# Completion semaphores for the stack sends in the attention front, split by buffer half

A Trainium2 kernel in raw Bass, reviewed for correctness before it was run.

## The reference

~~~python
import numpy as np
import jax
import jax.numpy as jnp
def _softmax(x, axis=-1):
    return jax.nn.softmax(x, axis=axis)
def _gelu(x):
    return jax.nn.gelu(x, approximate=True)
def _silu(x):
    return jax.nn.silu(x)
def _sigmoid(x):
    return jax.nn.sigmoid(x)
def _layernorm(x, axis=-1, eps=1e-05):
    m = jnp.mean(x, axis=axis, keepdims=True)
    v = jnp.var(x, axis=axis, keepdims=True)
    return (x - m) / jnp.sqrt(v + eps)
def _scatter_add(tgt, idx, src, axis=0):
    return tgt.at[idx].add(src)
def _segment_sum(src, seg, n):
    return jax.ops.segment_sum(src, seg, n)
kernel_name = 'mk_hybrid_d1_jaxref_r8_0f6c97'
def setup_inputs(seed: int=0):
    np.random.seed(seed)
    _w = jnp.asarray
    def _L0_attn_a_setup():
        import jax, jax.numpy as jnp
        import numpy as np
        B, N, D = (4, 512, 128)
        H, DH = (16, 64)
        DFF = 512
        M = 64
        EPS_KERN = 1e-06
        EPS_LN = 1e-06
        def _softmax_kernel_feats(data, proj, is_query):
            dn = 1.0 / jnp.sqrt(jnp.sqrt(jnp.float32(data.shape[-1])))
            ratio = 1.0 / jnp.sqrt(jnp.float32(proj.shape[0]))
            data_dash = jnp.einsum('bnhd,md->bnhm', data * dn, proj)
            diag = jnp.sum(jnp.square(data), axis=-1, keepdims=True) * (dn * dn) / 2.0
            if is_query:
                mx = jnp.max(data_dash, axis=-1, keepdims=True)
            else:
                mx = jnp.max(data_dash)
            return ratio * (jnp.exp(data_dash - diag - mx) + EPS_KERN)
        def _layernorm(x, g, b):
            mu = jnp.mean(x, axis=-1, keepdims=True)
            var = jnp.mean(jnp.square(x - mu), axis=-1, keepdims=True)
            return (x - mu) * jax.lax.rsqrt(var + EPS_LN) * g + b
        def _encoder_forward(x, Wq, Wk, Wv, Wo, proj, W1, b1, W2, b2, ln1_g, ln1_b, ln2_g, ln2_b):
            q = jnp.einsum('bnd,dhk->bnhk', x, Wq)
            k = jnp.einsum('bnd,dhk->bnhk', x, Wk)
            v = jnp.einsum('bnd,dhk->bnhk', x, Wv)
            qf = _softmax_kernel_feats(q, proj, True)
            kf = _softmax_kernel_feats(k, proj, False)
            kv = jnp.einsum('bnhm,bnhd->bhmd', kf, v)
            num = jnp.einsum('bnhm,bhmd->bnhd', qf, kv)
            den = jnp.einsum('bnhm,bhm->bnh', qf, jnp.sum(kf, axis=1))
            attn = num / den[..., None]
            attn_out = jnp.einsum('bnhd,hdo->bno', attn, Wo)
            out1 = _layernorm(x + attn_out, ln1_g, ln1_b)
            h = jax.nn.elu(out1 @ W1 + b1)
            ffn_out = h @ W2 + b2
            return _layernorm(out1 + ffn_out, ln2_g, ln2_b)
        key = jax.random.key(seed)
        ks = jax.random.split(key, 12)
        s = 0.02
        inp = {'x': jax.random.normal(ks[0], (B, N, D), jnp.float32), 'Wq': jax.random.normal(ks[1], (D, H, DH), jnp.float32) * s, 'Wk': jax.random.normal(ks[2], (D, H, DH), jnp.float32) * s, 'Wv': jax.random.normal(ks[3], (D, H, DH), jnp.float32) * s, 'Wo': jax.random.normal(ks[4], (H, DH, D), jnp.float32) * s, 'proj': jax.random.normal(ks[5], (M, DH), jnp.float32), 'W1': jax.random.normal(ks[6], (D, DFF), jnp.float32) * s, 'b1': jnp.zeros((DFF,), jnp.float32), 'W2': jax.random.normal(ks[7], (DFF, D), jnp.float32) * s, 'b2': jnp.zeros((D,), jnp.float32), 'ln1_g': jnp.ones((D,), jnp.float32), 'ln1_b': jnp.zeros((D,), jnp.float32), 'ln2_g': jnp.ones((D,), jnp.float32), 'ln2_b': jnp.zeros((D,), jnp.float32)}
        return inp
    _L0_attn_a_in = _L0_attn_a_setup()
    def _L0_attn_b_setup():
        import jax, jax.numpy as jnp
        import numpy as np
        D_MODEL = 128
        NUM_HEADS = 16
        HEAD_DIM = D_MODEL // NUM_HEADS
        MAX_SEQ_LEN = 256
        def _rope_tables(seq_len, head_dim):
            inv_freq = 1.0 / 10000.0 ** (jnp.arange(0, head_dim, 2, dtype=jnp.float32) / head_dim)
            pos = jnp.arange(seq_len, dtype=jnp.float32)
            freqs = jnp.einsum('i,j->ij', pos, inv_freq)
            return (jnp.cos(freqs), jnp.sin(freqs))
        def _apply_rope(x, cos_half, sin_half):
            x_even = x[..., ::2]
            x_odd = x[..., 1::2]
            rot_even = x_even * cos_half - x_odd * sin_half
            rot_odd = x_even * sin_half + x_odd * cos_half
            return jnp.stack([rot_even, rot_odd], axis=-1).reshape(x.shape)
        key = jax.random.key(seed)
        ks = jax.random.split(key, 9)
        B, S = (2, 256)
        glorot = lambda k: jax.random.normal(k, (D_MODEL, D_MODEL), dtype=jnp.float32) * (1.0 / np.sqrt(D_MODEL))
        return {'x': jax.random.normal(ks[0], (B, S, D_MODEL), dtype=jnp.float32), 'wq': glorot(ks[1]), 'bq': jnp.zeros((D_MODEL,), jnp.float32), 'wk': glorot(ks[2]), 'bk': jnp.zeros((D_MODEL,), jnp.float32), 'wv': glorot(ks[3]), 'bv': jnp.zeros((D_MODEL,), jnp.float32), 'wo': glorot(ks[4]), 'bo': jnp.zeros((D_MODEL,), jnp.float32)}
    _L0_attn_b_in = _L0_attn_b_setup()
    def _L0_ffn_setup():
        import jax, jax.numpy as jnp
        import numpy as np
        B, S, D, H, E, F, K = (2, 128, 128, 16, 8, 512, 2)
        EPS = 1e-05
        def _layernorm(x, g, b):
            mu = jnp.mean(x, axis=-1, keepdims=True)
            var = jnp.mean(jnp.square(x - mu), axis=-1, keepdims=True)
            return (x - mu) * jax.lax.rsqrt(var + EPS) * g + b
        key = jax.random.key(seed)
        ks = jax.random.split(key, 12)
        w = lambda k, shape: jax.random.normal(k, shape, dtype=jnp.float32) * 0.02
        return {'x': jax.random.normal(ks[0], (B, S, D), dtype=jnp.float32), 'ln1_g': jnp.ones((D,), jnp.float32), 'ln1_b': jnp.zeros((D,), jnp.float32), 'ln2_g': jnp.ones((D,), jnp.float32), 'ln2_b': jnp.zeros((D,), jnp.float32), 'Wq': w(ks[1], (D, D)), 'Wk': w(ks[2], (D, D)), 'Wv': w(ks[3], (D, D)), 'Wo': w(ks[4], (D, D)), 'Wg': w(ks[5], (D, E)), 'W1': w(ks[6], (E, D, F)), 'b1': jnp.zeros((E, F), jnp.float32), 'W2': w(ks[7], (E, F, D)), 'b2': jnp.zeros((E, D), jnp.float32)}
    _L0_ffn_in = _L0_ffn_setup()
    _d = {'L0_attn_a_x': _L0_attn_a_in['x'], 'L0_attn_a_Wq': _L0_attn_a_in['Wq'], 'L0_attn_a_Wk': _L0_attn_a_in['Wk'], 'L0_attn_a_Wv': _L0_attn_a_in['Wv'], 'L0_attn_a_Wo': _L0_attn_a_in['Wo'], 'L0_attn_a_proj': _L0_attn_a_in['proj'], 'L0_attn_a_W1': _L0_attn_a_in['W1'], 'L0_attn_a_b1': _L0_attn_a_in['b1'], 'L0_attn_a_W2': _L0_attn_a_in['W2'], 'L0_attn_a_b2': _L0_attn_a_in['b2'], 'L0_attn_a_ln1_g': _L0_attn_a_in['ln1_g'], 'L0_attn_a_ln1_b': _L0_attn_a_in['ln1_b'], 'L0_attn_a_ln2_g': _L0_attn_a_in['ln2_g'], 'L0_attn_a_ln2_b': _L0_attn_a_in['ln2_b'], 'L0_attn_b_wq': _L0_attn_b_in['wq'], 'L0_attn_b_bq': _L0_attn_b_in['bq'], 'L0_attn_b_wk': _L0_attn_b_in['wk'], 'L0_attn_b_bk': _L0_attn_b_in['bk'], 'L0_attn_b_wv': _L0_attn_b_in['wv'], 'L0_attn_b_bv': _L0_attn_b_in['bv'], 'L0_attn_b_wo': _L0_attn_b_in['wo'], 'L0_attn_b_bo': _L0_attn_b_in['bo'], 'L0_ffn_ln1_g': _L0_ffn_in['ln1_g'], 'L0_ffn_ln1_b': _L0_ffn_in['ln1_b'], 'L0_ffn_ln2_g': _L0_ffn_in['ln2_g'], 'L0_ffn_ln2_b': _L0_ffn_in['ln2_b'], 'L0_ffn_Wq': _L0_ffn_in['Wq'], 'L0_ffn_Wk': _L0_ffn_in['Wk'], 'L0_ffn_Wv': _L0_ffn_in['Wv'], 'L0_ffn_Wo': _L0_ffn_in['Wo'], 'L0_ffn_Wg': _L0_ffn_in['Wg'], 'L0_ffn_W1': _L0_ffn_in['W1'], 'L0_ffn_b1': _L0_ffn_in['b1'], 'L0_ffn_W2': _L0_ffn_in['W2'], 'L0_ffn_b2': _L0_ffn_in['b2']}
    _x0 = _d['L0_attn_a_x']
    _d['L0_attn_a_x'] = jax.random.normal(jax.random.fold_in(jax.random.key(seed), 1), (8, 512, 128), dtype=_x0.dtype)
    del _x0
    return _d
def reference(L0_attn_a_x, L0_attn_a_Wq, L0_attn_a_Wk, L0_attn_a_Wv, L0_attn_a_Wo, L0_attn_a_proj, L0_attn_a_W1, L0_attn_a_b1, L0_attn_a_W2, L0_attn_a_b2, L0_attn_a_ln1_g, L0_attn_a_ln1_b, L0_attn_a_ln2_g, L0_attn_a_ln2_b, L0_attn_b_wq, L0_attn_b_bq, L0_attn_b_wk, L0_attn_b_bk, L0_attn_b_wv, L0_attn_b_bv, L0_attn_b_wo, L0_attn_b_bo, L0_ffn_ln1_g, L0_ffn_ln1_b, L0_ffn_ln2_g, L0_ffn_ln2_b, L0_ffn_Wq, L0_ffn_Wk, L0_ffn_Wv, L0_ffn_Wo, L0_ffn_Wg, L0_ffn_W1, L0_ffn_b1, L0_ffn_W2, L0_ffn_b2):
    def _L0_attn_a_ref(x, Wq, Wk, Wv, Wo, proj, W1, b1, W2, b2, ln1_g, ln1_b, ln2_g, ln2_b):
        import jax, jax.numpy as jnp
        import numpy as np
        B, N, D = (4, 512, 128)
        H, DH = (16, 64)
        DFF = 512
        M = 64
        EPS_KERN = 1e-06
        EPS_LN = 1e-06
        def _softmax_kernel_feats(data, proj, is_query):
            dn = 1.0 / jnp.sqrt(jnp.sqrt(jnp.float32(data.shape[-1])))
            ratio = 1.0 / jnp.sqrt(jnp.float32(proj.shape[0]))
            data_dash = jnp.einsum('bnhd,md->bnhm', data * dn, proj)
            diag = jnp.sum(jnp.square(data), axis=-1, keepdims=True) * (dn * dn) / 2.0
            if is_query:
                mx = jnp.max(data_dash, axis=-1, keepdims=True)
            else:
                mx = jnp.max(data_dash)
            return ratio * (jnp.exp(data_dash - diag - mx) + EPS_KERN)
        def _layernorm(x, g, b):
            mu = jnp.mean(x, axis=-1, keepdims=True)
            var = jnp.mean(jnp.square(x - mu), axis=-1, keepdims=True)
            return (x - mu) * jax.lax.rsqrt(var + EPS_LN) * g + b
        def _encoder_forward(x, Wq, Wk, Wv, Wo, proj, W1, b1, W2, b2, ln1_g, ln1_b, ln2_g, ln2_b):
            q = jnp.einsum('bnd,dhk->bnhk', x, Wq)
            k = jnp.einsum('bnd,dhk->bnhk', x, Wk)
            v = jnp.einsum('bnd,dhk->bnhk', x, Wv)
            qf = _softmax_kernel_feats(q, proj, True)
            kf = _softmax_kernel_feats(k, proj, False)
            kv = jnp.einsum('bnhm,bnhd->bhmd', kf, v)
            num = jnp.einsum('bnhm,bhmd->bnhd', qf, kv)
            den = jnp.einsum('bnhm,bhm->bnh', qf, jnp.sum(kf, axis=1))
            attn = num / den[..., None]
            attn_out = jnp.einsum('bnhd,hdo->bno', attn, Wo)
            out1 = _layernorm(x + attn_out, ln1_g, ln1_b)
            h = jax.nn.elu(out1 @ W1 + b1)
            ffn_out = h @ W2 + b2
            return _layernorm(out1 + ffn_out, ln2_g, ln2_b)
        return _encoder_forward(x, Wq, Wk, Wv, Wo, proj, W1, b1, W2, b2, ln1_g, ln1_b, ln2_g, ln2_b)
    def _L0_attn_b_ref(x, wq, bq, wk, bk, wv, bv, wo, bo):
        import jax, jax.numpy as jnp
        import numpy as np
        D_MODEL = 128
        NUM_HEADS = 16
        HEAD_DIM = D_MODEL // NUM_HEADS
        MAX_SEQ_LEN = 256
        def _rope_tables(seq_len, head_dim):
            inv_freq = 1.0 / 10000.0 ** (jnp.arange(0, head_dim, 2, dtype=jnp.float32) / head_dim)
            pos = jnp.arange(seq_len, dtype=jnp.float32)
            freqs = jnp.einsum('i,j->ij', pos, inv_freq)
            return (jnp.cos(freqs), jnp.sin(freqs))
        def _apply_rope(x, cos_half, sin_half):
            x_even = x[..., ::2]
            x_odd = x[..., 1::2]
            rot_even = x_even * cos_half - x_odd * sin_half
            rot_odd = x_even * sin_half + x_odd * cos_half
            return jnp.stack([rot_even, rot_odd], axis=-1).reshape(x.shape)
        B, S, _ = x.shape
        q = (x @ wq + bq).reshape(B, S, NUM_HEADS, HEAD_DIM)
        k = (x @ wk + bk).reshape(B, S, NUM_HEADS, HEAD_DIM)
        v = (x @ wv + bv).reshape(B, S, NUM_HEADS, HEAD_DIM)
        cos, sin = _rope_tables(S, HEAD_DIM)
        cos = cos[None, :, None, :]
        sin = sin[None, :, None, :]
        q = _apply_rope(q, cos, sin)
        k = _apply_rope(k, cos, sin)
        q = q.transpose(0, 2, 1, 3)
        k = k.transpose(0, 2, 1, 3)
        v = v.transpose(0, 2, 1, 3)
        scores = jnp.einsum('bhqd,bhkd->bhqk', q, k) / jnp.sqrt(jnp.float32(HEAD_DIM))
        causal = jnp.where(jnp.tril(jnp.ones((S, S), jnp.float32)) == 0, -1000000000.0, 0.0)
        scores = scores + causal
        attn = jax.nn.softmax(scores, axis=-1)
        out = jnp.einsum('bhqk,bhkd->bhqd', attn, v)
        out = out.transpose(0, 2, 1, 3).reshape(B, S, D_MODEL)
        return out @ wo + bo
    def _L0_ffn_ref(x, ln1_g, ln1_b, ln2_g, ln2_b, Wq, Wk, Wv, Wo, Wg, W1, b1, W2, b2):
        import jax, jax.numpy as jnp
        import numpy as np
        B, S, D, H, E, F, K = (2, 128, 128, 16, 8, 512, 2)
        EPS = 1e-05
        def _layernorm(x, g, b):
            mu = jnp.mean(x, axis=-1, keepdims=True)
            var = jnp.mean(jnp.square(x - mu), axis=-1, keepdims=True)
            return (x - mu) * jax.lax.rsqrt(var + EPS) * g + b
        Bb, Ss, Dd = x.shape
        Dh = Dd // H
        h = _layernorm(x, ln1_g, ln1_b)
        q = (h @ Wq).reshape(Bb, Ss, H, Dh)
        k = (h @ Wk).reshape(Bb, Ss, H, Dh)
        v = (h @ Wv).reshape(Bb, Ss, H, Dh)
        scores = jnp.einsum('bqhd,bkhd->bhqk', q, k) / jnp.sqrt(jnp.float32(Dh))
        attn = jax.nn.softmax(scores, axis=-1)
        ctx = jnp.einsum('bhqk,bkhd->bqhd', attn, v).reshape(Bb, Ss, Dd)
        x = x + ctx @ Wo
        m = _layernorm(x, ln2_g, ln2_b)
        xt = m.reshape(-1, Dd)
        T = xt.shape[0]
        probs = jax.nn.softmax(xt @ Wg, axis=-1)
        wts, idx = jax.lax.top_k(probs, K)
        wts = wts / jnp.sum(wts, axis=-1, keepdims=True)
        h1 = jax.nn.gelu(jnp.einsum('td,edf->etf', xt, W1) + b1[:, None, :])
        ye = jnp.einsum('etf,efd->etd', h1, W2) + b2[:, None, :]
        sel = ye[idx, jnp.arange(T)[:, None], :]
        moe_out = jnp.sum(wts[..., None] * sel, axis=1).reshape(Bb, Ss, Dd)
        return x + moe_out
    x = L0_attn_a_x
    x = x + _L0_attn_a_ref(_layernorm(x, axis=-1), L0_attn_a_Wq, L0_attn_a_Wk, L0_attn_a_Wv, L0_attn_a_Wo, L0_attn_a_proj, L0_attn_a_W1, L0_attn_a_b1, L0_attn_a_W2, L0_attn_a_b2, L0_attn_a_ln1_g, L0_attn_a_ln1_b, L0_attn_a_ln2_g, L0_attn_a_ln2_b)
    x = x + _L0_ffn_ref(_layernorm(x, axis=-1), L0_ffn_ln1_g, L0_ffn_ln1_b, L0_ffn_ln2_g, L0_ffn_ln2_b, L0_ffn_Wq, L0_ffn_Wk, L0_ffn_Wv, L0_ffn_Wo, L0_ffn_Wg, L0_ffn_W1, L0_ffn_b1, L0_ffn_W2, L0_ffn_b2)
    x = x + _L0_attn_b_ref(_layernorm(x, axis=-1), L0_attn_b_wq, L0_attn_b_bq, L0_attn_b_wk, L0_attn_b_bk, L0_attn_b_wv, L0_attn_b_bv, L0_attn_b_wo, L0_attn_b_bo)
    x = x + _L0_ffn_ref(_layernorm(x, axis=-1), L0_ffn_ln1_g, L0_ffn_ln1_b, L0_ffn_ln2_g, L0_ffn_ln2_b, L0_ffn_Wq, L0_ffn_Wk, L0_ffn_Wv, L0_ffn_Wo, L0_ffn_Wg, L0_ffn_W1, L0_ffn_b1, L0_ffn_W2, L0_ffn_b2)
    return x
_drawn_inputs = setup_inputs
def setup_inputs(seed=0):
    import zlib
    import numpy as np
    out = dict(_drawn_inputs(seed))
    spreads = {'L0_attn_a_b1': (0.0, 0.339),
     'L0_attn_a_b2': (0.0, 0.1),
     'L0_attn_a_ln1_g': (1.0, 0.2),
     'L0_attn_a_ln1_b': (0.0, 0.1),
     'L0_attn_a_ln2_g': (1.0, 0.2),
     'L0_attn_a_ln2_b': (0.0, 0.1),
     'L0_attn_b_bq': (0.0, 2.0),
     'L0_attn_b_bk': (0.0, 2.0),
     'L0_attn_b_bv': (0.0, 0.395),
     'L0_attn_b_bo': (0.0, 0.422),
     'L0_ffn_ln1_g': (1.0, 0.6),
     'L0_ffn_ln1_b': (0.0, 0.8),
     'L0_ffn_ln2_g': (1.0, 0.6),
     'L0_ffn_ln2_b': (0.0, 2.0),
     'L0_ffn_b1': (0.0, 0.8),
     'L0_ffn_b2': (0.0, 0.471)}
    factors = {'L0_attn_a_Wq': 64.0,
     'L0_attn_a_Wk': 64.0,
     'L0_attn_a_Wv': 8.0,
     'L0_attn_a_Wo': 8.0,
     'L0_attn_a_proj': 64.0,
     'L0_ffn_Wq': 8.0,
     'L0_ffn_Wk': 8.0,
     'L0_ffn_Wv': 8.0,
     'L0_ffn_Wo': 8.0,
     'L0_ffn_W1': 3.118}
    for name, (base, spread) in spreads.items():
        noise = np.random.default_rng([zlib.crc32(name.encode()), seed]).standard_normal(out[name].shape)
        drawn = base * np.exp(spread * noise) if base else spread * noise
        out[name] = jnp.asarray(drawn.astype(out[name].dtype))
    for name, factor in factors.items():
        out[name] = (out[name] * factor).astype(out[name].dtype)
    return out
~~~

## The kernel before

This version failed with a semaphore race:

~~~text
SemaphoreRace: Activation (I-3805) waits for semaphore $123 L0f_stacks_sent >= 129, which can be met by SP (I-3919) (incremented it to 81), SP (I-3925) (incremented it to 97), SP (I-3930) (incremented it to 113), SP (I-3935) (incremented it to 129) and also by SP (I-3951) (incremented it to 145), SP (I-3957) (incremented it to 161), SP (I-3962) (incremented it to 177), SP (I-3967) (incremented it to 193): on hardware the wait may pass after either.
~~~

Parts that the change does not touch are left out, as marked.

~~~python
import math
from contextlib import ExitStack
import numpy as np
import concourse.bass as bass
from concourse import mybir
F32 = mybir.dt.float32
BF16 = mybir.dt.bfloat16
ALU = mybir.AluOpType
ACT = mybir.ActivationFunctionType
AX = mybir.AxisListType
RMAX = bass.bass_isa.ReduceOp.max
P = 128
BATCHES, SEQ = 8, 512
QT = SEQ // P
TILES = BATCHES * QT
HEADS = 16
PH, PD, PM = 16, 64, 64
CH = PH * PM // P
EPS_KERN = 1e-6
FF = 512
FC = FF // P
HD = P // HEADS
GROUPS = 4
GH = HEADS // GROUPS
STEPS = BATCHES * GROUPS
PARTS = 3
ROWS = HD * PARTS * PARTS
STACK = ROWS + PARTS
EPSILONS = (1e-5, 1e-6)
EXPERTS = 8
# ... lines 31 to 33 left out
class Store:
    def __init__(self, nc, ctx):
        self.nc, self.ctx, self.sems = nc, ctx, []
    def sb(self, name, shape, dt=F32):
        return self.ctx.enter_context(self.nc.sbuf_tensor(name, shape, dt))
    def sem(self, name):
        self.sems.append(self.nc.alloc_semaphore(name))
# ... lines 41 to 88 left out
def build(nc, d, out, layers=3, probe=None):
    ctx = ExitStack()
    with ctx:
        st = Store(nc, ctx)
        ps = ctx.enter_context(nc.psum_tensor("ps", [P, 8, 512], F32))
# ... lines 94 to 254 left out
def performer_keys(nc, st, c, w, ps, x_res, y_all):
    k = {}
    A = P + 1
# ... lines 258 to 291 left out
    with nc.Block() as block:
# ... lines 293 to 350 left out
        def _(act):
# ... lines 352 to 358 left out
            def batch(b, par, before):
# ... lines 360 to 372 left out
                nc.scalar.activation(whole, whole, ACT.Exp, bias=nl[:, par:par + 1]).then_inc(exp_done, 1)
            act.sem_inc(exp_done, 1)
            act.sem_inc(g_saved, 1)
            batch(0, 0, False)
            with nc.scalar.Fori(0, (BATCHES - 2) // 2) as u:
# ... lines 378 to 382 left out
        def _(pe):
# ... lines 384 to 397 left out
            def batch(b, par, before):
# ... lines 399 to 404 left out
                for i in range(QT):
# ... lines 406 to 417 left out
                    if i == 1 and before:
                        add_up(b - 1, 1 - par)
            pe.sem_inc(g_ready, 1)
            batch(0, 0, False)
            with nc.tensor.Fori(0, (BATCHES - 2) // 2) as u:
# ... lines 423 to 429 left out
def performer_queries(nc, st, c, w, k, ps, x_res, y_all):
    A = P + 1
# ... lines 432 to 519 left out
    with nc.Block() as block:
        @block.gpsimd
        def _(pool):
            g = nc.gpsimd
            def batch(b):
# ... lines 525 to 537 left out
                if is_batch(b - 2):
# ... lines 539 to 545 left out
                    g.tensor_tensor(tiles_of(x_res, b - 2), tiles_of(x_res, b - 2), f2[:], ALU.add).then_inc(x_done, 1)
            pool.sem_inc(x_done, 1)
            batches(pool, batch)
        @block.vector
        def _(dve):
# ... lines 551 to 654 left out
            dve.wait_ge(shift_ready, 1)
            dve.sem_inc(h_ready, 1)
            batches(dve, batch)
        @block.scalar
# ... lines 659 to 725 left out
        def _(pe):
# ... lines 727 to 795 left out
            def batch(b):
                n = b * QT
                products(b, n, 0)
                turn(n - 1, 1)
                if is_batch(b - 2):
                    before_fill(b, n, 0)
                    up(b - 2, 0)
                denominators(b - 1, n - 1, 3)
                attend(b - 1, n - 2, 2)
                products(b, n + 1, 1)
                turn(n, 0)
                if is_batch(b - 2):
                    before_fill(b, n + 1, 1)
                    up(b - 2, 2)
                denominators(b, n, 0)
                attend(b - 1, n - 1, 3)
                products(b, n + 2, 2)
                turn(n + 1, 1)
                if is_batch(b + 1):
                    before_fill(b, n + 2, 2)
                    pe.wait_ge(gf_ready, b + 2)
                    for j in range(CH):
                        last = nc.tensor.transpose(ps[:, j // 4, (j % 4) * P:(j % 4 + 1) * P], gf[:, j, 0:P], c["ident"][:])
                    last.then_inc(gt_ps, 1)
                denominators(b, n + 1, 1)
                attend(b, n, 0)
                if is_batch(b - 2):
                    pe.wait_ge(h_ready, (b - 2) * FC + (FC + 1))
                    for i in range(QT):
                        for f in range(FC):
                            last = nc.tensor.matmul(ps[:, 7, i * P:(i + 1) * P], ht[:, f, i * P:(i + 1) * P], w["w2"][:, f, :],
                                                    start=f == 0, stop=f == FC - 1)
                    last.then_inc(down_ps, 1)
                products(b, n + 3, 3)
                if is_batch(b + 1):
                    pe.wait_ge(y_ready, b + 2)
                    if is_batch(b - 2):
                        pe.wait_ge(f_ready, b - 1)
                    elif is_batch(b - 1):
                        pe.wait_ge(o1t_ready, b - 1)
                    for i in range(QT):
                        last = nc.tensor.transpose(ps[:, 7, i * P:(i + 1) * P], y[:, i, :], c["ident"][:])
                    last.then_inc(yt_ps, 1)
                turn(n + 2, 0)
                if is_batch(b + 1):
                    before_fill(b, n + 3, 3)
                    pe.wait_ge(gt_ready, b + 2)
                    for h in range(PH):
                        r, j = (h % 2) * PM, h // 2
                        last = nc.tensor.matmul(ps[r:r + PM, j // 4, (j % 4) * P:(j % 4 + 1) * P],
                                                gt[:, h * PM:(h + 1) * PM], w["wvo"][:, h, :], start=True, stop=True)
                    last.then_inc(pv_ps, 1)
                denominators(b, n + 2, 2)
                attend(b, n + 1, 1)
                if is_batch(b - 1):
                    pe.wait_ge(o1_ready, b)
                    if is_batch(b + 1):
                        pe.wait_ge(yt_ready, b + 2)
                    elif is_batch(b - 2):
                        pe.wait_ge(f_ready, b - 1)
                    for i in range(QT):
                        last = nc.tensor.transpose(ps[:, 7, i * P:(i + 1) * P], o1[:, i, :], c["ident"][:])
                    last.then_inc(o1t_ps, 1)
            pe.sem_inc(down_ps, 1)
            batches(pe, batch)
def attention_memory(nc, st, name):
    a = {}
    a["q_dram"] = nc.dram_tensor(name + "_q_stacks", [BATCHES, P, PARTS, SEQ], BF16, kind="Internal").ap()
    a["k_dram"] = nc.dram_tensor(name + "_k_stacks", [BATCHES, PARTS, P, PARTS, SEQ], BF16, kind="Internal").ap()
    a["qs"] = st.sb(name + "_q_stack", [P, GROUPS, GH, SEQ], BF16)
    a["ks"] = st.sb(name + "_k_stack", [P, GROUPS, GH, SEQ], BF16)
    a["vs"] = st.sb(name + "_v_stack", [P, GROUPS, QT, GH, 32])
    a["pt"] = st.sb(name + "_probs_t", [P, 4, 2, SEQ])
    a["ot"] = st.sb(name + "_out_t", [P, SEQ])
    a["mx"] = st.sb(name + "_row_max", [P, 2, GH * QT])
    a["mp"] = st.sb(name + "_max_parts", [GH * QT, 2, PARTS, P], BF16)
    a["mr"] = st.sb(name + "_max_rest", [GH * QT, P])
    a["rec"] = st.sb(name + "_recip_sum", [P, QT, GH, 1])
    a["y"] = st.sb(name + "_front_y", [P, QT, P])
    a["z"] = st.sb(name + "_front_z", [P, QT, P])
    a["ht"] = st.sb(name + "_front_ht", [P, SEQ])
    a["full"] = st.sb(name + "_front_qk", [P, 2, SEQ])
    a["rest"] = st.sb(name + "_front_rest", [P, 2, SEQ])
    a["parts"] = st.sb(name + "_front_parts", [P, 2, 2, PARTS, SEQ], BF16)
    constants = st.sem(name + "_stack_constants")
    with nc.Block() as block:
        @block.vector
        def _(dve):
            nc.vector.memset(a["ks"][64:P, :, :, :], 1.0)
            nc.vector.memset(a["vs"][:], 0.0).then_inc(constants, 1)
            dve.wait_ge(constants, 1)
            nc.vector.memset(a["vs"][:, :, :, :, HD:HD + 1], 1.0)
    return a
def load_attention_weights(nc, d, c, name, rope, st, layer):
    if layer == 2:
        return c["ffn"]
    w = {}
    pre = "L0_attn_b_w" if rope else "L0_ffn_W"
    loads = []
    def add(key, shape, src):
        w[key] = st.sb(f"{name}_{key}", shape)
        loads.append((w[key], src))
    def column(v):
        return v.rearrange("(p o) -> p o", o=1)
    for n in "qkvo":
        add("w" + n, [P, P], d[pre + n])
    if rope:
        add("cos", [P, SEQ], d["rope_cos"])
        add("sin", [P, SEQ], d["rope_sin"])
        add("bq", [P, 1], column(d["L0_attn_b_bq"]))
        add("bk", [P, 1], column(d["L0_attn_b_bk"]))
        add("bv", [P, P], d["L0_attn_b_bv"].partition_broadcast(P))
        add("bo", [P, P], d["L0_attn_b_bo"].partition_broadcast(P))
        for n in "qk":
            w["w" + n + "s"] = st.sb(f"{name}_w{n}s", [P, P])
            w["b" + n + "s"] = st.sb(f"{name}_b{n}s", [P, 1])
    else:
        for n in ("ln1_g", "ln1_b", "ln2_g", "ln2_b"):
            add(n, [P, 1], column(d["L0_ffn_" + n]))
        add("wg", [P, EXPERTS], d["L0_ffn_Wg"])
        add("w1", [P, EXPERTS, FF], d["L0_ffn_W1"].rearrange("e p f -> p e f"))
        add("w2", [P, EXPERTS * FC, P], d["L0_ffn_W2"].rearrange("e (c p) o -> p (e c) o", p=P))
        add("b2", [EXPERTS, P], d["L0_ffn_b2"])
        add("b1r", [EXPERTS * FC, P], d["L0_ffn_b1"].rearrange("e (c p) -> (e c) p", p=P))
        add("rev", [P, QT, EXPERTS], d["expert_rank"])
        w["b1"] = st.sb(f"{name}_b1", [P, EXPERTS * FC])
        c["ffn"] = w
    loaded = st.sem(name + "_w_loaded")
    turned = st.sem(name + "_b1_turned")
    n_loads = len(loads) + (4 if rope else 0)
    ps = st.ctx.enter_context(ExitStack())
    with nc.Block() as block:
        @block.sync
        def _(sp):
            for dst, src in loads:
                sp.dma_start(dst[:], src).then_inc(loaded, 16)
            if rope:
                for n in "qk":
                    pairs = d["L0_attn_b_b" + n].rearrange("(a two o) -> a two o", two=2, o=1)
                    dst = w["b" + n + "s"]
                    for half in range(2):
                        sp.dma_start(dst[half:P:2, :], pairs[:, 1 - half, :], allow_slow_non_contiguous=True).then_inc(loaded, 16)
            sp.wait_ge(loaded, 16 * n_loads)
        if rope:
            @block.vector
            def _(dve):
                dve.wait_ge(loaded, 16 * n_loads)
                for n in "qk":
                    src = w["w" + n][:].rearrange("p (a two) -> p a two", two=2)
                    dst = w["w" + n + "s"][:].rearrange("p (a two) -> p a two", two=2)
                    for half in range(2):
                        nc.vector.tensor_copy(dst[:, :, half], src[:, :, 1 - half])
        else:
            @block.tensor
            def _(pe):
                pe.wait_ge(loaded, 16 * n_loads)
                nc.tensor.transpose(c["ps"][:, 0, 0:EXPERTS * FC], w["b1r"][:], c["ident"][0:EXPERTS * FC, 0:EXPERTS * FC]).then_inc(turned, 1)
            @block.vector
            def _(dve):
                dve.wait_ge(turned, 1)
                nc.vector.tensor_copy(w["b1"][:], c["ps"][:, 0, 0:EXPERTS * FC])
    return w
def attention_front(nc, name, rope, c, w, a, ps, x_res, y_all, v_all):
    mem = ExitStack()
    st = Store(nc, mem)
    name += "f_"
    norm = Norm(st, c, name + "norm", 1e-5)
    norms = 1 if rope else 2
    y, z, ht, full, rest, parts = (a[n] for n in ("y", "z", "ht", "full", "rest", "parts"))
    if rope:
        z = y
    y_ready = st.sem(name + "y_ready")
    y_saved = st.sem(name + "y_saved")
    z_ready = st.sem(name + "z_ready")
    zt_ps = st.sem(name + "zt_in_psum")
    ht_ready = st.sem(name + "ht_ready")
    qk_ps = st.sem(name + "qk_in_psum")
    v_ps = st.sem(name + "v_in_psum")
    v_saved = st.sem(name + "v_saved")
    full_ready = st.sem(name + "qk_ready")
    turn_step = st.sem(name + "rope_step")
    part1 = st.sem(name + "part1_ready")
    rest_ready = st.sem(name + "rest_ready")
    part2 = st.sem(name + "part2_ready")
    part3 = st.sem(name + "part3_ready")
    sent = st.sem(name + "stacks_sent")
    SENDS = 1 + PARTS
    with nc.Block() as block:
        @block.vector
        def _(dve):
            ys = [y[:, i, :] for i in range(QT)]
            zs = [z[:, i, :] for i in range(QT)]
            def measure_x(b):
                norm.measure(dve, b * norms, [tile_of(x_res, b * QT + i) for i in range(QT)])
            def norm_x(b, first=False):
                if not first:
                    dve.wait_ge(zt_ps if rope else y_saved, b)
                norm.apply(dve, b * norms, [tile_of(x_res, b * QT + i) for i in range(QT)],
                           ys).then_inc(z_ready if rope else y_ready, 1)
            def measure_y(b):
                dve.wait_ge(y_ready, b + 1)
                norm.measure(dve, b * 2 + 1, ys)
            def norm_y(b, first=False):
                if not first:
                    dve.wait_ge(zt_ps, b)
                norm.apply(dve, b * 2 + 1, ys, zs).then_inc(z_ready, 1)
            def rotate(b):
                dve.wait_ge(qk_ps, b + 1)
                for x in range(2):
                    bias, other = w["bq" if x == 0 else "bk"], w["bqs" if x == 0 else "bks"]
                    nc.vector.scalar_tensor_tensor(full[:, x, :], ps[:, 1 + x, :], bias[:, 0:1], w["cos"][:],
                                                   ALU.add, ALU.mult)
                    nc.vector.scalar_tensor_tensor(rest[:, x, :], ps[:, 4 + x, :], other[:, 0:1], w["sin"][:],
                                                   ALU.add, ALU.mult).then_inc(turn_step, 1)
                for x in range(2):
                    dve.wait_ge(turn_step, b * 2 + (x + 1))
                    nc.vector.tensor_tensor(full[:, x, :], full[:, x, :], rest[:, x, :], ALU.add).then_inc(full_ready, 1)
                dve.wait_ge(v_ps, b + 1)
                nc.vector.tensor_tensor(tiles_of(v_all, b), ps[:, 3, :].rearrange("p (i e) -> p i e", i=QT),
                                        w["bv"][:].rearrange("p (o e) -> p o e", o=1).to_broadcast([P, QT, P]),
                                        ALU.add).then_inc(v_saved, 1)
                dve.wait_ge(full_ready, b * 2 + 3)
            def second_part(b, par):
                for x in range(2):
                    dve.wait_ge(part1, b * 2 + (x + 1))
                    nc.vector.tensor_tensor(rest[:, x, :], full[:, x, :], parts[:, par, x, 0, :], ALU.subtract).then_inc(rest_ready, 1)
            def third_part(b, par):
                for x in range(2):
                    dve.wait_ge(part2, b * 2 + (x + 1))
                    nc.vector.tensor_tensor(parts[:, par, x, 2, :], rest[:, x, :], parts[:, par, x, 1, :],
                                            ALU.subtract).then_inc(part3, 1)
                dve.wait_ge(part3, b * 2 + 2)
            if rope:
                dve.sem_inc(full_ready, 1)
                dve.sem_inc(v_saved, 1)
            dve.sem_inc(rest_ready, 1)
            measure_x(0)
            norm_x(0, True)
            if not rope:
                measure_y(0)
                norm_y(0, True)
            def batch(b, par):
                measure_x(b + 1)
                if rope:
                    rotate(b)
                    norm_x(b + 1)
                    second_part(b, par)
                else:
                    norm_x(b + 1)
                    measure_y(b + 1)
                    second_part(b, par)
                    norm_y(b + 1)
                third_part(b, par)
            with nc.vector.Fori(0, BATCHES // 2 - 1) as u:
                for par in range(2):
                    batch(u * 2 + par, par)
            batch(BATCHES - 2, 0)
            if rope:
                rotate(BATCHES - 1)
            second_part(BATCHES - 1, 1)
            third_part(BATCHES - 1, 1)
        @block.gpsimd
        def _(pool):
            def rstd(b):
                for i in range(norms):
                    norm.pool(pool, b * norms + i)
                    if i == 0 and not rope:
                        pool.wait_ge(y_ready, b + 1)
                        nc.gpsimd.tensor_copy(tiles_of(y_all, b), y[:]).then_inc(y_saved, 1)
            with nc.gpsimd.Fori(0, BATCHES) as b:
                rstd(b)
        @block.scalar
        def _(act):
            if not rope:
                act.sem_inc(full_ready, 1)
                act.sem_inc(v_saved, 1)
            def batch(b, par):
                act.wait_ge(zt_ps, b + 1)
                if rope:
                    nc.scalar.copy(ht[:], ps[:, 0, :]).then_inc(ht_ready, 1)
                else:
                    nc.scalar.activation(ht[:], ps[:, 0, :], ACT.Identity, bias=w["ln1_b"][:, 0:1],
                                         scale=w["ln1_g"][:, 0:1]).then_inc(ht_ready, 1)
                    act.wait_ge(qk_ps, b + 1)
                    act.wait_ge(rest_ready, b * 2 + 1)
                    for x in range(2):
                        nc.scalar.copy(full[:, x, :], ps[:, 1 + x, :]).then_inc(full_ready, 1)
                act.wait_ge(sent, b * (16 * SENDS) + 1)
                for x in range(2):
                    act.wait_ge(full_ready, b * 2 + (x + 2))
                    nc.scalar.copy(parts[:, par, x, 0, :], full[:, x, :]).then_inc(part1, 1)
                if not rope:
                    act.wait_ge(v_ps, b + 1)
                    nc.scalar.copy(tiles_of(v_all, b), ps[:, 3, :].rearrange("p (i e) -> p i e", i=QT)).then_inc(v_saved, 1)
                for x in range(2):
                    act.wait_ge(rest_ready, b * 2 + (x + 2))
                    nc.scalar.copy(parts[:, par, x, 1, :], rest[:, x, :]).then_inc(part2, 1)
            with nc.scalar.Fori(0, BATCHES // 2) as u:
                for par in range(2):
                    batch(u * 2 + par, par)
        @block.tensor
        def _(pe):
            with nc.tensor.Fori(0, BATCHES) as b:
                pe.wait_ge(z_ready, b + 1)
                for i in range(QT):
                    last = nc.tensor.transpose(ps[:, 0, i * P:(i + 1) * P], z[:, i, :], c["ident"][:])
                last.then_inc(zt_ps, 1)
                pe.wait_ge(ht_ready, b + 1)
                pe.wait_ge(full_ready, b * 2 + 1)
                for x, m in enumerate(("wq", "wk")):
                    last = nc.tensor.matmul(ps[:, 1 + x, :], w[m][:], ht[:], start=True, stop=True)
                    if rope:
                        last = nc.tensor.matmul(ps[:, 4 + x, :], w[m + "s"][:], ht[:], start=True, stop=True)
                last.then_inc(qk_ps, 1)
                pe.wait_ge(v_saved, b + 1)
                for i in range(QT):
                    last = nc.tensor.matmul(ps[:, 3, i * P:(i + 1) * P], ht[:, i * P:(i + 1) * P], w["wv"][:],
                                            start=True, stop=True)
                last.then_inc(v_ps, 1)
        @block.sync
        def _(sp):
            sp.sem_inc(sent, 16 * SENDS + 1)
            with nc.sync.Fori(0, BATCHES // 2) as u:
                for par in range(2):
                    b = u * 2 + par
                    sp.wait_ge(part1, b * 2 + 2)
                    sp.wait_ge(part2, b * 2 + 2)
                    sp.wait_ge(part3, b * 2 + 1)
                    sp.dma_start(a["q_dram"][bass.ds(b, 1), :, :, :].rearrange("a d i t -> (a d) i t"),
                                 parts[:, par, 0, :, :]).then_inc(sent, 16)
                    sp.wait_ge(part3, b * 2 + 2)
                    for i in range(PARTS):
                        sp.dma_start(a["k_dram"][bass.ds(b, 1), :, :, i, :].rearrange("a j d t -> d (a j) t"),
                                     parts[:, par, 1, :, :]).then_inc(sent, 16)
            sp.wait_ge(sent, 16 * SENDS * (BATCHES + 1) + 1)
    st.clear()
    mem.close()
def attention_main(nc, name, causal, c, a, ps, v_all, ctx_all):
    st = Store(nc, ExitStack())
    name += "m_"
    qs, ks, vs, pt, ot, mx, mp, mr, rec = (a[n] for n in ("qs", "ks", "vs", "pt", "ot", "mx", "mp", "mr", "rec"))
    UNITS = 2 * QT
    MAXES = GH * QT
    OUT_BANK, MISC = 6, 7
    scale = HD ** -0.5
    loaded = [st.sem(f"{name}stacks_loaded{g}") for g in range(GROUPS)]
    m_loaded = [st.sem(f"{name}max_loaded{g}") for g in range(GROUPS)]
    s_ready = st.sem(name + "scores_ready")
    max_done = st.sem(name + "max_done")
    mt_ready = st.sem(name + "max_transposed")
    m_step = st.sem(name + "max_split_step")
    m_split = st.sem(name + "max_split")
    st_ready = st.sem(name + "scores_t_ready")
    exp_done = st.sem(name + "exp_done")
    vs_ready = st.sem(name + "v_ready")
    pv_done = st.sem(name + "pv_done")
    ot_ready = st.sem(name + "out_copied")
    ott_ready = st.sem(name + "out_transposed")
    rec_ready = st.sem(name + "recip_ready")
    ctx_done = st.sem(name + "ctx_done")
    def keys(i):
        return (i + 1) * P if causal else SEQ
    def first_query(kt):
        return kt * P if causal else 0
    def steps(eng, step):
        step(0, 0)
        with eng.Fori(0, BATCHES - 1) as b:
            for g in range(GROUPS):
                step(b * GROUPS + (g + 1), (g + 1) % GROUPS)
        for t in range(STEPS - 3, STEPS):
            step(t, t % GROUPS)
    def has(t, ahead):
        return not isinstance(t, int) or 0 <= t + ahead < STEPS
    with nc.Block() as block:
        @block.sync
        def _(sp):
            def load(b, g):
                mine = slice(g * GH * HD, (g + 1) * GH * HD)
                for j in range(PARTS):
                    rows = slice(j * HD * PARTS, (j + 1) * HD * PARTS)
                    sp.dma_start(qs[rows, g, :, :], a["q_dram"][bass.ds(b, 1), mine, :, :].rearrange(
                        "a (h e) i t -> (a e i) h t", h=GH)).then_inc(loaded[g], 16)
                    sp.dma_start(ks[rows, g, :, :], a["k_dram"][bass.ds(b, 1), j, mine, :, :].rearrange(
                        "a (h e) i t -> (a e i) h t", h=GH)).then_inc(loaded[g], 16)
            def send_max(s, g):
                sp.wait_ge(m_split, s + 1)
                for i in range(PARTS):
                    sp.dma_start(qs[ROWS + i:ROWS + i + 1, g, :, :].rearrange("p h (i q) -> p (h i) q", i=QT),
                                 mp[:, g % 2, i, :]).then_inc(m_loaded[g], 16)
            for g in range(GROUPS):
                load(0, g)
            send_max(0, 0)
            with nc.sync.Fori(0, BATCHES - 1) as b:
                for g in range(GROUPS):
                    t = b * GROUPS + g
                    send_max(t + 1, (g + 1) % GROUPS)
                    sp.wait_ge(st_ready, (t + 1) * UNITS)
                    load(b + 1, g)
            for t in range(STEPS - GROUPS, STEPS - 1):
                send_max(t + 1, (t + 1) % GROUPS)
            for g in range(GROUPS):
                sp.wait_ge(m_loaded[g], 16 * PARTS * BATCHES)
        @block.gpsimd
        def _(pool):
            def v_stack(b, g, wait):
                if wait:
                    pool.wait_ge(pv_done, (b * GROUPS + (g - GROUPS + 1)) * QT)
                last = nc.gpsimd.tensor_copy(
                    vs[:, g, :, :, 0:HD],
                    tiles_of(v_all, b)[:, :, g * GH * HD:(g + 1) * GH * HD].rearrange("p i (h e) -> p i h e", h=GH))
                last.then_inc(vs_ready, 1)
            for g in range(GROUPS):
                v_stack(0, g, False)
            with nc.gpsimd.Fori(0, BATCHES - 1) as b:
                for g in range(GROUPS):
                    v_stack(b + 1, g, True)
        @block.vector
        def _(dve):
            def maxima(s, g, u):
                i, h = u // GH, u % GH
                dve.wait_ge(s_ready, s * MAXES + (u + 1))
                if u == 0:
                    at(dve, mt_ready, s - 1)
                nc.vector.reduce_max(mx[:, g % 2, h * QT + i:h * QT + i + 1], ps[:, u % 2, 0:keys(i)], AX.X).then_inc(max_done, 1)
            def split_max(s, g):
                if not isinstance(s, int) or s >= 2:
                    g2 = (g - 2) % GROUPS
                    dve.wait_ge(m_loaded[g2], sent_before(s, g))
                dve.wait_ge(mt_ready, s + 1)
                m = ps[0:MAXES, MISC, 0:P]
                p1, p2, p3 = (mp[:, g % 2, i, :] for i in range(PARTS))
                nc.vector.tensor_scalar(p1, m, -1.0, None, ALU.mult).then_inc(m_step, 1)
                dve.wait_ge(m_step, s * 3 + 1)
                nc.vector.scalar_tensor_tensor(mr[:], m, -1.0, p1, ALU.mult, ALU.subtract).then_inc(m_step, 1)
                dve.wait_ge(m_step, s * 3 + 2)
                nc.vector.tensor_copy(p2, mr[:]).then_inc(m_step, 1)
                dve.wait_ge(m_step, s * 3 + 3)
                nc.vector.tensor_tensor(p3, mr[:], p2, ALU.subtract).then_inc(m_split, 1)
            def sent_before(s, g):
                if isinstance(s, int):
                    return 16 * PARTS * ((s - 2) // GROUPS + 1)
                return (s - (2 + (g - 2) % GROUPS)) * (16 * PARTS // GROUPS) + 16 * PARTS
            def context(t, g):
                dve.wait_ge(ott_ready, t + 2)
                o = ps[:, MISC, :].rearrange("p (i h e) -> p i h e", i=QT, h=GH)
                nc.vector.reciprocal(rec[:], o[:, :, :, HD:HD + 1]).then_inc(rec_ready, 1)
                dve.wait_ge(rec_ready, t + 1)
                dst = ctx_all[:, bass.ds(t - g, QT), g * GH * HD:(g + 1) * GH * HD].rearrange("p i (h e) -> p i h e", h=GH)
                nc.vector.tensor_tensor(dst, o[:, :, :, 0:HD], rec[:].to_broadcast([P, QT, GH, HD]), ALU.mult).then_inc(ctx_done, 1)
            def step(t, g):
                for u in range(UNITS):
                    if has(t, 2):
                        for n in range(2):
                            maxima(t + 2, (g + 2) % GROUPS, 2 * u + n)
                    if u == 0 and has(t, 1):
                        split_max(t + 1, (g + 1) % GROUPS)
                    if u == 4 and has(t, -1):
                        context(t - 1, (g - 1) % GROUPS)
            dve.sem_inc(ctx_done, 1)
            for u in range(MAXES):
                maxima(0, 0, u)
            split_max(0, 0)
            for u in range(MAXES):
                maxima(1, 1, u)
            steps(nc.vector, step)
            context(STEPS - 1, GROUPS - 1)
        @block.scalar
        def _(act):
            def exponential(t, g, u):
                kt, q0 = u // 2, first_query(u // 2)
                act.wait_ge(st_ready, t * UNITS + (u + 1))
                at(act, pv_done, t * QT + (kt - 1))
                nc.scalar.activation(pt[:, u % 4, :, q0:SEQ], ps[:, 2 + 2 * (u % 2):4 + 2 * (u % 2), q0:SEQ],
                                     ACT.Exp, scale=scale).then_inc(exp_done, 1)
            def copy_out(t):
                act.wait_ge(pv_done, (t + 1) * QT)
                act.wait_ge(ott_ready, t + 1)
                nc.scalar.copy(ot[:], ps[:, OUT_BANK, :]).then_inc(ot_ready, 1)
            def step(t, g):
                for u in range(UNITS):
                    exponential(t, g, u)
                    if u == 1 and has(t, -1):
                        copy_out(t - 1)
            steps(nc.scalar, step)
            copy_out(STEPS - 1)
        @block.tensor
        def _(pe):
            def first_pass(s, g, u, b_count):
                i, h = u // GH, u % GH
                if u == 0:
                    pe.wait_ge(loaded[g], b_count * (2 * PARTS * 16))
                at(pe, max_done, s * MAXES + (u - 1))
                q = qs[0:ROWS, g, h, i * P:(i + 1) * P]
                last = nc.tensor.matmul(ps[:, u % 2, 0:keys(i)], q, ks[0:ROWS, g, h, 0:keys(i)],
                                        start=True, stop=not causal)
                if causal:
                    last = nc.tensor.matmul(ps[:, u % 2, i * P:(i + 1) * P], c["identb"][:], c["after_q"][:],
                                            start=False, stop=True)
                last.then_inc(s_ready, 1)
            def turn_max(s, g):
                pe.wait_ge(max_done, (s + 1) * MAXES)
                at(pe, ctx_done, s - 1)
                nc.tensor.transpose(ps[0:MAXES, MISC, 0:P], mx[:, g % 2, :], c["ident"][:]).then_inc(mt_ready, 1)
            def second_pass(t, g, u, b_count):
                kt, q0 = u // 2, first_query(u // 2)
                if u == 0:
                    pe.wait_ge(m_loaded[g], b_count * (16 * PARTS))
                at(pe, exp_done, t * UNITS + (u - 1))
                for n in range(2):
                    h = 2 * (u % 2) + n
                    bank = 2 + 2 * (u % 2) + n
                    last = nc.tensor.matmul(ps[:, bank, q0:SEQ], ks[0:STACK, g, h, kt * P:(kt + 1) * P],
                                            qs[0:STACK, g, h, q0:SEQ], start=True, stop=not causal)
                    if causal:
                        last = nc.tensor.matmul(ps[:, bank, q0:q0 + P], c["identb"][:], c["after_k"][:],
                                                start=False, stop=True)
                last.then_inc(st_ready, 1)
            def values(t, g, kt):
                q0 = first_query(kt)
                pe.wait_ge(exp_done, t * UNITS + (2 * kt + 2))
# ... lines 1316 to 1344 left out
            def uses(t, g):
                if isinstance(t, int):
                    return t // GROUPS + 1
                return Quotient(t - g)
            pe.sem_inc(ott_ready, 1)
            for u in range(MAXES):
                first_pass(0, 0, u, 1)
# ... lines 1352 to 1364 left out
def attention_back(nc, name, c, w, ps, x_res, ctx_all):
# ... lines 1366 to 1377 left out
    with nc.Block() as block:
# ... lines 1379 to 1403 left out
        def _(dve):
            dve.sem_inc(sub_ready, 1)
            with nc.vector.Fori(0, BATCHES) as b:
                dve.wait_ge(o_ps, b + 1)
# ... lines 1408 to 1415 left out
def experts(nc, name, d, c, w, ps, x_res, y_all, ctx_all, out):
# ... lines 1417 to 1419 left out
    SLOTS = EXPERTS
# ... lines 1421 to 1465 left out
    G_STEPS = 13
# ... lines 1467 to 1472 left out
    with nc.Block() as block:
# ... lines 1474 to 1482 left out
        def _(pe):
# ... lines 1484 to 1535 left out
            def batch(b, par, more):
                for e in range(EXPERTS):
# ... lines 1538 to 1544 left out
                    down(e, n)
            pe.sem_inc(down_ps, 1)
            for slot in range(SLOTS):
                prepare(0, 0, slot)
# ... lines 1549 to 1583 left out
        def _(dve):
# ... lines 1585 to 1639 left out
            def batch(b, par, more):
                for e in range(EXPERTS):
                    if more:
                        prepare(b + 1, 1 - par, e)
                    add(b, par, e, b * EXPERTS + e)
            dve.sem_inc(added, 2)
            for slot in range(SLOTS):
                prepare(0, 0, slot)
# ... lines 1648 to 1659 left out
_INS = ["L0_attn_a_x", "L0_attn_a_Wq", "L0_attn_a_Wk", "L0_attn_a_Wv", "L0_attn_a_Wo", "L0_attn_a_proj",
# ... lines 1661 to 1678 left out
def kernel(**inputs):
# ... lines 1680 to 1684 left out
    for n, a in given.items():
        arrays[f"in_{n}"] = a
        d[n] = nc.dram_tensor(f"in_{n}", a.shape, mybir.dt.from_np(a.dtype), kind="ExternalInput").ap()
    out = nc.dram_tensor("out_x", (BATCHES, SEQ, P), F32, kind="ExternalOutput").ap()
# ... lines 1689 to 1692 left out
~~~

## The change

The attention front splits q and k into three bf16 parts, keeps them in a two-half buffer `parts`, and sends each batch's half to DRAM with four DMAs. The change gives each half its own completion semaphore, so ScalarE's wait before it refills a half counts only the sends that read that half. The initial credit becomes 1 per semaphore, the wait threshold counts trips of the pair loop, and SP drains both semaphores at the end.

~~~diff
--- before.py
+++ after.py
@@ -977,9 +977,9 @@
     part1 = st.sem(name + "part1_ready")
     rest_ready = st.sem(name + "rest_ready")
     part2 = st.sem(name + "part2_ready")
     part3 = st.sem(name + "part3_ready")
-    sent = st.sem(name + "stacks_sent")
+    sent = [st.sem(f"{name}stacks_sent{par}") for par in range(2)]
     SENDS = 1 + PARTS
     with nc.Block() as block:
         @block.vector
         def _(dve):
@@ -1068,9 +1068,10 @@
         def _(act):
             if not rope:
                 act.sem_inc(full_ready, 1)
                 act.sem_inc(v_saved, 1)
-            def batch(b, par):
+            def batch(u, par):
+                b = u * 2 + par
                 act.wait_ge(zt_ps, b + 1)
                 if rope:
                     nc.scalar.copy(ht[:], ps[:, 0, :]).then_inc(ht_ready, 1)
                 else:
@@ -1079,9 +1080,9 @@
                     act.wait_ge(qk_ps, b + 1)
                     act.wait_ge(rest_ready, b * 2 + 1)
                     for x in range(2):
                         nc.scalar.copy(full[:, x, :], ps[:, 1 + x, :]).then_inc(full_ready, 1)
-                act.wait_ge(sent, b * (16 * SENDS) + 1)
+                act.wait_ge(sent[par], u * (16 * SENDS) + 1)
                 for x in range(2):
                     act.wait_ge(full_ready, b * 2 + (x + 2))
                     nc.scalar.copy(parts[:, par, x, 0, :], full[:, x, :]).then_inc(part1, 1)
                 if not rope:
@@ -1091,9 +1092,9 @@
                     act.wait_ge(rest_ready, b * 2 + (x + 2))
                     nc.scalar.copy(parts[:, par, x, 1, :], rest[:, x, :]).then_inc(part2, 1)
             with nc.scalar.Fori(0, BATCHES // 2) as u:
                 for par in range(2):
-                    batch(u * 2 + par, par)
+                    batch(u, par)
         @block.tensor
         def _(pe):
             with nc.tensor.Fori(0, BATCHES) as b:
                 pe.wait_ge(z_ready, b + 1)
@@ -1113,22 +1114,24 @@
                                             start=True, stop=True)
                 last.then_inc(v_ps, 1)
         @block.sync
         def _(sp):
-            sp.sem_inc(sent, 16 * SENDS + 1)
+            for par in range(2):
+                sp.sem_inc(sent[par], 1)
             with nc.sync.Fori(0, BATCHES // 2) as u:
                 for par in range(2):
                     b = u * 2 + par
                     sp.wait_ge(part1, b * 2 + 2)
                     sp.wait_ge(part2, b * 2 + 2)
                     sp.wait_ge(part3, b * 2 + 1)
                     sp.dma_start(a["q_dram"][bass.ds(b, 1), :, :, :].rearrange("a d i t -> (a d) i t"),
-                                 parts[:, par, 0, :, :]).then_inc(sent, 16)
+                                 parts[:, par, 0, :, :]).then_inc(sent[par], 16)
                     sp.wait_ge(part3, b * 2 + 2)
                     for i in range(PARTS):
                         sp.dma_start(a["k_dram"][bass.ds(b, 1), :, :, i, :].rearrange("a j d t -> d (a j) t"),
-                                     parts[:, par, 1, :, :]).then_inc(sent, 16)
-            sp.wait_ge(sent, 16 * SENDS * (BATCHES + 1) + 1)
+                                     parts[:, par, 1, :, :]).then_inc(sent[par], 16)
+            for par in range(2):
+                sp.wait_ge(sent[par], 16 * SENDS * (BATCHES // 2) + 1)
     st.clear()
     mem.close()
 def attention_main(nc, name, causal, c, a, ps, v_all, ctx_all):
     st = Store(nc, ExitStack())
~~~

## The check

The check is the build for the chip, then a run in the instruction-level simulator with its race detector on. The run must end, and the outputs must be finite and agree with the reference within bounds. The ways it can end:

A. it passes
B. a data race: two accesses to the same memory (SBUF, PSUM or DRAM) that nothing orders, a PSUM bank conflict among them
C. a semaphore race: a wait that different increments can meet, or an increment or clear that is not ordered with a wait and can change what the wait sees
D. deadlock or hang: instructions wait on each other for ever, whether the build finds the cycle, the simulator stops, or the run times out
E. NaN or inf turns up in an output or on the way
F. wrong values: finite, but they differ from the reference by more than the check allows
G. a read of memory that was never written or still holds another tile's data, or an access out of bounds
H. the build refuses the kernel: no space, an operand or instruction that the hardware rules do not allow, or a check of the builder such as low-precision accumulation
I. the chip stops the program with an error

## The review, before the run

**The old fault.** With one counter, batch 2 waited for 129 while batch 1's sends, up to 193, could already be in flight. The Trainium skill's page "DMA: Bandwidth & Descriptors" warns about two in-flight DMAs sharing a semaphore and advises one per in-flight slot. The change does that, with one per half.

**Counts on `sent[par]`.** SP adds 1 first. Each trip `u` adds one q send and `PARTS` = 3 k sends, which is 4 × 16 = 64.
- ScalarE waits for `u * (16 * SENDS) + 1`, which is 1, 65, 129, 193 for u = 0..3.
- Value 1 is met by `sp.sem_inc(sent[par], 1)` alone. Value 65 needs all four sends of trip 0, in whatever order they land.
- After u = 3 the total is 1 + 4 × 64 = 257. The final wait is `16 * SENDS * (BATCHES // 2) + 1` = 257, so it neither hangs nor passes early.

**Can a later send meet an earlier wait?** Trip `u`'s sends on this half are issued after `sp.wait_ge(part1, b * 2 + 2)`. ScalarE raises `part1` for that batch only after its wait on `sent[par]`. Every increment above `u*64 + 1` is therefore ordered behind the wait for `u*64 + 1`. The other half's sends, which may be in flight, now go to another semaphore. For the final drain, trip 2's sends are known complete before trip 3's are issued, by the same chain.

**Reuse of `parts[:, par]`.**
- Slots 0 and 1 are written by ScalarE after the wait.
- Slot 2 is written by VectorE in `third_part`, after `dve.wait_ge(part2, b * 2 + (x + 1))`. ScalarE raises `part2` after the same `sent` wait, so the VectorE write is ordered behind the old sends too.
- The q send waits for `part1` and `part2` at 2b+2 and `part3` at 2b+1. The k sends also wait for `part3` at 2b+2. Each reads finished data.

**`full` and `rest`.**
- Without rope, ScalarE refills `full` after `rest_ready` reaches 2b+1, which with the initial 1 means both subtractions of batch b−1 are done.
- VectorE refills `rest` only after `third_part` has waited for both `part2` copies of the previous batch.
- With rope, `rotate(b)` follows `second_part(b-1)` and `third_part(b-1)` in VectorE order, so the same waits cover it.

**PSUM banks.**
- Bank 0 is rewritten after `ht_ready`.
- Banks 1 and 2 (4 and 5 with rope) are rewritten after `full_ready` reaches 2b+1.
- Bank 3 is rewritten after `v_saved` reaches b+1.
- The initial credits match these counts.

**Deadlock.** Batch b on ScalarE needs the sends of b−2. Those need only parts already made for b−2. VectorE's prefetch, `norm_x(b + 1)`, needs `y_saved` or `zt_ps` of batch b, and neither depends on the sends. No cycle appears.

**Indices and names.** `batch(u, par)` recomputes `b = u * 2 + par`, and its caller now passes `u`, so no `b` is doubled twice. Each remaining use of `sent` in the front is indexed. `attention_main` defines no `sent` of its own, only `sent_before`.

**Semaphore supply and clearing.** Each front takes one more semaphore, created through `st.sem`, so `st.clear()` should cover it. The list form is already used for `loaded` and `m_loaded`. `attention_main` alone creates 23, so the front is unlikely to be the peak.

**DRAM.** Each batch writes its own slice of `q_dram`, and each k send its own `i` slice of `k_dram`. The drain orders all of these before the main stage's loads.

**Later stages.** In `attention_main`, `load(b + 1, g)` waits for `st_ready` of the step that used the old stack. `send_max` for the same group depends on a later `m_split`. In `split_max`, the loop formula gives 48 at s = 2, matching the integer form. These per-group semaphores have the same safe shape.

**Numerics.** No arithmetic changes.

**Least trust.** The least certain part is what runs after this front: the back stage, the experts and the rope layer. The earlier report may have stopped the check before reaching them, and much of that code is not shown. In the changed code each suspicion is closed.

Chances: A 0.80, B 0.04, C 0.06, D 0.02, E 0.01, F 0.04, G 0.01, H 0.02, I 0.00.

Forecast: A

## The result

The version passed the check.

## Why

**What the failing run shows.** The old single counter started at 65, and each batch added 64. ScalarE's wait for batch 2 asked for 2 × 64 + 1 = 129, meant as "batch 0's four sends have landed".

Batch 1's four sends, which carry the count to 193, were not ordered behind that wait. The report names exactly these two sets: increments to 81 through 129, and increments to 145 through 193. On hardware, partial completions of batch 1 could have filled the count while SP was still sending batch 0's half of `parts`.

**Why the new wait is unambiguous.** Apart from SP's credit of 1, `sent[par]` counts only sends that read `parts[:, par, ...]`. The thresholds in `act.wait_ge(sent[par], u * (16 * SENDS) + 1)` are 1, 65, 129 and 193.

After SP's credit of 1, trip u can raise the count only to 64(u + 1) + 1. Its sends follow `sp.wait_ge(part1, b * 2 + 2)`, and ScalarE raises `part1` for that batch only after its own wait on `sent[par]`. Every increment above the threshold is therefore behind the wait. All the earlier sends on that half are needed to reach it, so the order in which they finish does not matter.

**Refill of the third part.** VectorE writes slot 2 and never waits on `sent`. It is covered through `dve.wait_ge(part2, b * 2 + (x + 1))`, because ScalarE raises `part2` after the same `sent[par]` wait.

**The drain.** Each counter ends at 1 + 4 × 64 = 257, and the last wait asks for `16 * SENDS * (BATCHES // 2) + 1` = 257. The writes to `q_dram` and `k_dram` have landed before SP leaves the block.

**Slips that would have broken it.**
- Keeping the threshold `b * (16 * SENDS) + 1`: batch 1 would wait for 65 on `sent[1]`, which holds 1. SP's sends for batch 1 stand behind ScalarE's `part1`, so both engines would stop.
- Keeping the credit of `16 * SENDS + 1`: the wait for 65 at u = 1 would pass at once, and ScalarE could overwrite a half that is still being sent.
- Keeping the old final wait of 64 × 9 + 1 = 577: SP would never leave the block.

None of these three was run.

**What decides and what does not.** The earlier version failed on this counter. The version that differs only in this counter, its thresholds, its credit and its drain passed, so the split removed the reported race. The pass also covers the later layers and stages, but the lines left out cannot be traced here. Nothing shown settles whether the old version would have produced wrong numbers.

## On a chip

No chip run is shown. By the Trainium skill's page "DMA: Bandwidth & Descriptors", only the full increment means that a DMA's data has landed. The code's per-half waits ask for full counts above the credit, so that part of the ordering argument carries over. The same page also asks that a DMA semaphore be 0 at its first DMA use and be waited on in multiples of 16. The credit of 1 and thresholds such as 65 depart from that rule, and nothing shown tells what the chip makes of it. The simulator pass alone does not prove the ordering on silicon, nor the accuracy there.

## The review in hindsight

The review was right, and one step decided it. It traced whether a later send can meet an earlier wait, and found that trip u's sends stand behind `part1`, which stands behind ScalarE's wait on the same semaphore. It also checked all four thresholds and the total of 257 with numbers, and the two together closed the reported race and a hang from a wrong count on this semaphore.

It also followed VectorE's slot-2 write through `part2` to the `sent` wait, a writer with no wait of its own on that semaphore.

One count is off. The review says `attention_main` creates 23 semaphores, but the printed code creates 21: four `loaded`, four `m_loaded` and thirteen single ones. The front creates 16 after the change, besides any inside `Norm`, whose body is left out. The comparison was only a supporting argument, so the forecast did not depend on it.

The deadlock step's remark that neither `y_saved` nor `zt_ps` of batch b depends on the sends is too strong. Through ScalarE's earlier waits both depend on the sends of older batches, such as b−4. Those sends do not depend on the prefetch of batch b+1, so the conclusion of no cycle there stands.

## What to carry to other kernels

When two buffer halves can have DMAs in flight at once, give each half its own completion semaphore, as the Trainium skill advises for in-flight slots. After such a split, recompute every number tied to the old counter: the starting credit, the threshold's loop index and the final drain. Then check that each increment above a threshold is issued only after the wait for that threshold has passed, or once its issuer knows all the increments that the wait counts complete, and trace every writer of the buffer back to that wait.
